# A change to a kernel

A Trainium2 kernel in raw Bass. Each change is traced through the code before it is run; then its result is given, and at the end why.

## The inputs

From the reference program:

~~~python
kernel_name = 'mk_flamingo_gated_d1_seqx_r8_41ea64'
~~~

The reference program's inputs, by name, type and shape:

~~~text
x: float32 [64, 64, 256]
ctx_2048: float32 [64, 64, 256]
mask_1xSxS2_ff0: float32 [1, 64, 64]
g_xattn: float32 [1]
g_ffn: float32 [1]
L0_xattn_Wq: float32 [256, 2048]
L0_xattn_bq: float32 [2048]
L0_xattn_Wk: float32 [256, 512]
L0_xattn_bk: float32 [512]
L0_xattn_Wv: float32 [256, 512]
L0_xattn_bv: float32 [512]
L0_xattn_Wo: float32 [2048, 256]
L0_xattn_qn_w: float32 [128]
L0_xattn_kn_w: float32 [128]
L0_ffn_gate_w: float32 [8, 256]
L0_ffn_expert_fc1: float32 [8, 176, 256]
L0_ffn_expert_fc2: float32 [8, 176, 256]
L0_ffn_expert_proj: float32 [8, 256, 176]
L0_ffn_shared_fc1: float32 [704, 256]
L0_ffn_shared_fc2: float32 [704, 256]
L0_ffn_shared_proj: float32 [256, 704]
L0_ffn_shared_gate_w: float32 [1, 256]
~~~

## The kernel

This version passes the check below. Parts that the changes do not touch are left out, as marked.

~~~python
from contextlib import ExitStack
import numpy as np
import concourse.bass as bass
from concourse import mybir
F32 = mybir.dt.float32
F32R = mybir.dt.float32r
F16 = mybir.dt.float16
BF16 = mybir.dt.bfloat16
U32 = mybir.dt.uint32
I32 = mybir.dt.int32
ACT = mybir.ActivationFunctionType
ALU = mybir.AluOpType
AX = mybir.AxisListType
P = 128
C = 256
KC = C // P
HD = 128
NH = 16
NKV = 4
GQ = NH // NKV
SEQ = 64
BANK = 512
Q8 = 8
QF = NH * HD
KVF = NKV * HD
# ... lines 26 to 28 left out
NE = 8
F_SHARED = 704
F_MOE = 176
SH_CHUNKS = -(-F_SHARED // P)
SH_TAIL = F_SHARED - (SH_CHUNKS - 1) * P
RAW_CHUNKS = 4
HALF_ROWS = P // 2
GROUP = 512
GT = GROUP // P
# ... lines 38 to 42 left out
    eng.matmul(out, stat_hi, mov_lo, start=False, stop=False)
    return eng.matmul(out, stat_lo, mov_hi, start=False, stop=last)
# ... lines 45 to 50 stand in the diff
    return bank.rearrange("p (m f) -> p m f", m=2 * KC), dst[:, c, :, :]
def attention_pass(nc, ins, kept, scratch):
    x_tok = ins["x"].rearrange("b s c -> (b s) c")
    ctx_tok = ins["ctx"].rearrange("b s c -> (b s) c")
    T = x_tok.shape[0] // P
    x1_dram, x2h_dram, x2l_dram = scratch["x1"], scratch["x2h"], scratch["x2l"]
    x2_dram, sorted_x = scratch["x2"], scratch["sorted_x"]
    ident, logits = kept["ident"], kept["logits"]
    ZP = 96
    ZC = sorted_x.shape[0] * C // (T * ZP)
    with ExitStack() as es:
        def sb(name, shape, dt=F32):
            return es.enter_context(nc.sbuf_tensor(name, shape, dt))
        def sem(name):
# ... lines 65 to 71 stand in the diff
        gate_rows = sb("gate_rows", [NE + 1, C])
        gate_t = sb("gate_t", [P, KC, NE + 1])
# ... lines 74 to 87 left out
        qk = sb("qk", [P, QF + KVF])
        sq_junk = sb("sq_junk", [P, QF + KVF], BF16)
# ... lines 90 to 92 left out
        v32 = sb("v32", [P, KVF])
        v_own = sb("v_own", [P, 2, 2, KVF], F32R)
# ... lines 95 to 108 left out
        zeros = sb("zeros", [ZP, ZC])
# ... lines 110 to 129 left out
        proj_done = sem("proj_done")
# ... lines 131 to 149 left out
        raw_fc_in, cleared, x1_out, x2_out = kept["raw_fc_in"], kept["cleared"], kept["x1_out"], kept["x2_out"]
        prep_turned, prep_high, prep_low = kept["prep_turned"], kept["prep_high"], kept["prep_low"]
# ... lines 152 to 158 stand in the diff
        bank_of = (4, 0, 1, 2, 3, 4)
        FIRST_ORDER = (0, 1, 2, 5, 3, 4)
        def weight_piece(w, col, h, l):
            rows = w.rearrange("(k p) n -> p k n", p=P)
            return (h[:, :, col:col + BANK], l[:, :, col:col + BANK], rows[:, :, col % QF:col % QF + BANK])
# ... lines 164 to 166 left out
        wo_rows = ins["Wo"].rearrange("(h p) n -> p h n", p=P)
        pieces = [own_columns(ins["Wk"], 0, wkv_h, wkv_l), weight_piece(ins["Wq"], 0, wq_h, wq_l),
                  weight_piece(ins["Wq"], BANK, wq_h, wq_l), own_columns(ins["Wv"], KVF, wkv_h, wkv_l),
                  weight_piece(ins["Wq"], 2 * BANK, wq_h, wq_l), weight_piece(ins["Wq"], 3 * BANK, wq_h, wq_l)]
# ... lines 171 to 204 left out
        def _(sp):
# ... lines 206 to 219 left out
            load_bias(0, ins["bk"], QF)
            load_piece(1)
            load_bias(1, ins["bq"][0:2 * BANK], 0)
# ... lines 223 to 225 left out
            load_bias(2, ins["bv"], QF + KVF)
            load_tile(0, 1, 1)
            load_bias(3, ins["bq"][2 * BANK:QF], 2 * BANK)
            sp.dma_start(mask[0:SEQ, :], ins["mask"][0, :, :]).then_inc(consts_in, 16)
            sp.dma_start(mask[SEQ:P, :], ins["mask"][0, :, :]).then_inc(consts_in, 16)
            for n, w in enumerate((ins["qn"], ins["kn"])):
                sp.dma_start(norm_rows[:, n, :], w.partition_broadcast(P)).then_inc(consts_in, 16)
                sp.dma_start(norm_cols[:, n:n + 1], w.rearrange("(p a) -> p a", a=1)).then_inc(consts_in, 16)
            sp.dma_start(gate_rows[0:NE, :], ins["gate_w"]).then_inc(consts_in, 16)
            sp.dma_start(gate_rows[NE:NE + 1, :], ins["shared_gate_w"]).then_inc(consts_in, 16)
            for n, g in enumerate((ins["g_xattn"], ins["g_ffn"])):
                sp.dma_start(kept["gates"][:, n:n + 1], g.partition_broadcast(P)).then_inc(consts_in, 16)
            def step(k, p, t):
# ... lines 239 to 241 left out
                    load_tile(*at(k, p, 2), t + 2)
                if isinstance(t, int) and t == 0:
# ... lines 244 to 249 stand in the diff
                        for f, w in enumerate((ins["shared_fc1"], ins["shared_fc2"])):
                            sp.dma_start(kept["raw_fc"][0:r, c - RAW_CHUNKS, f, :], w[c * P:c * P + r, :]
                                         ).then_inc(raw_fc_in, 16)
                if isinstance(t, int) and t == T - 2:
                    sp.wait_ge(raw_l, len(pieces))
                    for c in range(RAW_CHUNKS):
                        for f, w in enumerate((ins["shared_fc1"], ins["shared_fc2"])):
                            sp.dma_start(kept["raw_fc"][:, c, f, :], w[c * P:(c + 1) * P, :]).then_inc(raw_fc_in, 16)
                if has(t, 0):
                    sp.dma_start(sorted_x[bass.ds(t * (ZP * ZC // C), ZP * ZC // C), :].rearrange(
                        "(p a) c -> p (a c)", p=ZP), zeros[:, :]).then_inc(cleared, 16)
                    wait_for(sp, x1_ready, t - 1)
                    sp.dma_start(xr[:, p, :], x_tok[bass.ds(t * P, P), :]).then_inc(xr_in[p], 16)
                if has(t, -2):
# ... lines 264 to 268 left out
                    sp.dma_start(x2h_dram[:, :, cols].rearrange("k p n -> p k n"),
                                 x2_h[:, p, :, :].bitcast(F32)).then_inc(x2_out[p], 16)
                    sp.dma_start(x2l_dram[:, :, cols].rearrange("k p n -> p k n"),
                                 x2_l[:, p, :, :].bitcast(F32)).then_inc(x2_out[p], 16)
# ... lines 273 to 344 left out
        def _(act):
# ... lines 346 to 348 left out
            def x_highs(t):
                act.wait_ge(x_turned, t + 1)
                wait_for(act, proj_done, t * 6)
# ... lines 352 to 380 left out
            def step(k, p, t):
# ... lines 382 to 387 left out
                if drain:
                    act.wait_ge(proj_done, 6 * T)
# ... lines 390 to 405 left out
                if has(t, -2):
# ... lines 407 to 411 left out
                    wait_for(act, x2_out[p], pk * 32)
# ... lines 413 to 472 left out
                if first:
                    act.activation(tanh_g[:, :], kept["gates"][:, :], ACT.Tanh).then_inc(gates_done, 1)
            turns(step)(act)
        @block.vector
        def _(dve):
# ... lines 478 to 508 left out
            def add_bias(t, j):
                dve.wait_ge(proj_done, t * 6 + nth(t, j))
# ... lines 511 to 517 left out
                dst = v32[:, :] if j == 5 else qk[:, col:col + BANK]
# ... lines 519 to 539 left out
            dve.memset(zeros[:, :], 0.0).then_inc(zeros_ready, 1)
# ... lines 541 to 582 left out
            def shared_low(n):
                dve.wait_ge(prep_high, n + 1)
                view, high = up_view(work[:, up_bank[n], :], w12_h, n)
                dve.tensor_tensor(up_view(work[:, up_bank[n], :], w12_l, n)[1], view, high, ALU.subtract
                                  ).then_inc(prep_low, 1)
# ... lines 588 to 685 left out
        def _(pe):
            def turn_tile(p, t):
                pe.wait_ge(xn_ready, t + 1)
                for s, src in enumerate((xn[:, :], ct[:, p, :])):
                    for kc in range(KC):
                        at_ = (s * KC + kc) * P
                        ins_ = pe.transpose(turn[:, 1, at_:at_ + P], src[:, kc * P:kc * P + P], ident[:, :])
                ins_.then_inc(x_turned, 1)
            def project(t, j):
# ... lines 695 to 705 left out
                src = 1 if j in (0, 5) else 0
# ... lines 707 to 712 left out
                ins_.then_inc(proj_done, 1)
            def turn_heads(j):
                col = QF if j == 0 else (j - 1) * BANK
                bank = j % 2
# ... lines 717 to 720 left out
            def scores(t, u):
                for pair in range(GQ):
                    h = u * Q8 + 2 * pair
                    g = h // GQ
                    for b in range(2):
                        own = slice(b * SEQ, b * SEQ + SEQ)
                        at_ = (2 * pair + b) * SEQ
# ... lines 728 to 763 left out
            def turn_up(c):
                r = min(P, F_SHARED - c * P)
                for m in range(2 * KC):
                    f, kc = m // KC, m % KC
                    at_ = m * P if r == P else kc * P + f * HALF_ROWS
                    ins_ = pe.transpose(work[:, up_bank[c], at_:at_ + r],
                                        kept["raw_fc"][0:r, c % RAW_CHUNKS, f, kc * P:(kc + 1) * P], ident[0:r, 0:r])
# ... lines 771 to 782 left out
            def step(k, p, t):
# ... lines 784 to 786 left out
                if drain:
                    pe.wait_ge(raw_fc_in, RAW_CHUNKS * 32)
                    pe.wait_ge(proj_taken, 6 * T)
                    for n in range(3):
                        turn_up(n)
# ... lines 792 to 798 stand in the diff
                        turn_probs(t - 1, 0)
                    if has(t, 0):
                        project(t, j)
                    if j == 2 and has(t, -2):
                        pe.wait_ge(xn2_ready, t - 1)
                        for kc in range(KC):
                            ins_ = pe.transpose(yb[:, C + kc * P:C + kc * P + P], xn2[:, p, kc * P:kc * P + P], ident[:, :])
# ... lines 806 to 810 left out
                for u in range(2):
# ... lines 812 to 815 left out
                    if u == 1 and has(t, -2):
                        pe.wait_ge(x2_split, t - 1)
                        for kc in range(KC):
                            ins_ = pe.matmul(yb[:, 0:NE + 1], x2t[:, kc, :], gate_t[:, kc, :],
                                             start=(kc == 0), stop=(kc == KC - 1))
                        ins_.then_inc(lg_done, 1)
                    if has(t, -1):
# ... lines 823 to 825 left out
                        elif u == 0:
                            pe.wait_ge(s_taken, t * 2)
                            pe.wait_ge(prep_low, 2)
# ... lines 829 to 852 left out
def ffn_pass(nc, ins, kept, scratch, out):
    T = kept["logits"].shape[1]
    NG = T // GT
    x1_dram, x2h_dram, x2l_dram = scratch["x1"], scratch["x2h"], scratch["x2l"]
    x2_dram, sorted_x, sorted_y, part_dram = scratch["x2"], scratch["sorted_x"], scratch["sorted_y"], scratch["part"]
    out_tok = out.rearrange("b s c -> (b s) c")
    ident, logits, tanh_g = kept["ident"], kept["logits"], kept["tanh_g"]
    NB = sorted_x.shape[0] // P
    FA, FB = P, F_MOE - P
    F2 = 2 * F_MOE
    HALF = P // 2
    FULL = SH_CHUNKS - 1
    assert SH_TAIL == HALF and FB <= HALF
    BEFORE = NG - 4
# ... lines 867 to 870 left out
    with ExitStack() as es:
        def sb(name, shape, dt=F32):
            return es.enter_context(nc.sbuf_tensor(name, shape, dt))
        def sem(name):
            return es.enter_context(nc.semaphore(name))
        w12_h, w12_l = shared_up(kept["early_w"])
        W12 = SH_CHUNKS * 2 * KC * P
        wp_h = kept["early_w"][:, 2 * W12:2 * W12 + SH_CHUNKS * C].rearrange("p (c n) -> p c n", c=SH_CHUNKS)
# ... lines 879 to 883 left out
        ep_h = ex_all[:, 2 * EX_FC:2 * EX_FC + EX_P].rearrange("p (s n) -> p s n", s=2)
        ep_l = ex_all[:, 2 * EX_FC + EX_P:].rearrange("p (s n) -> p s n", s=2)
# ... lines 886 to 894 stand in the diff
        hit, left = (work2[:, i * T * NE:(i + 1) * T * NE].rearrange("p (t e) -> p t e", e=NE) for i in range(2))
        before = [sb(f"before{i}", [P, T // 2 + T, NE]) for i in range(2)]
# ... lines 897 to 902 left out
        slot = sb("slot", [P, 2, T], U32)
        n_blocks, start_row = sb("n_blocks", [P, NE]), sb("start_row", [P, NE])
# ... lines 905 to 913 stand in the diff
        act_s = sb("act_s", [P, 2, GROUP])
        hid = sb("hid", [P, 2, GROUP])
        hid_h, hid_l = sb("hid_h", [P, 2, GROUP], F32R), sb("hid_l", [P, 2, GROUP], F32R)
        XR = 4
        xrow = sb("xrow", [P, XR, C])
        xb = raw_p[:, 0:4 * C].rearrange("p (m b c) -> p m b c", m=2, b=2)
        yb_sb = raw_p[:, 4 * C:8 * C].rearrange("p (m b c) -> p m b c", m=2, b=2)
        silu_b = raw_p[:, 8 * C:8 * C + 2 * F_MOE].rearrange("p (b c) -> p b c", b=2)
# ... lines 922 to 925 left out
        ht_l = hid_l[:, :, 0:2 * P].rearrange("p m (b f) -> p m b f", b=2)
        ps = es.enter_context(nc.psum_tensor("ps", [P, 8, BANK], F32))
# ... lines 928 to 934 stand in the diff
        route = sem("route")
        route_exp, gate_exp = sem("route_exp"), sem("gate_exp")
# ... lines 937 to 939 left out
        xrow_out = kept["xrow_out"]
        xg_in = [sem(f"xg_in{i}") for i in range(2)]
# ... lines 942 to 955 left out
        y_in = kept["y_in"]
        prep = [("fc", c) for c in range(SH_CHUNKS)]
        prep += [("proj", (c, c + 1)) for c in range(0, SH_CHUNKS, 2)]
        ex_prep = [(e, kind) for e in range(NE) for kind in range(KC + 1)]
        beside = {(2 + m // 2 // SH_CHUNKS, m // 2 % SH_CHUNKS): (m, m + 1) for m in range(0, len(ex_prep), 2)}
        gather_order = [n for pair in zip(range(BEFORE, NG), range(BEFORE)) for n in pair]
        own_tiles, older_tiles = {4: (0, 1), 5: (2, 3)}, {1: (0, 1), 2: (2, 3)}
        order = gather_order[:-2] + [BEFORE - 1, NG - 1]
        jobs = [(n, x1_dram, part_dram, n % 2) for n in range(BEFORE)]
        jobs += [(n, x1_dram if n >= BEFORE else part_dram, out_tok, i % 4) for i, n in enumerate(order)]
        job_of = {n: BEFORE + i for i, n in enumerate(order)}
# ... lines 967 to 970 left out
        def rows_of_hidden(c):
# ... lines 972 to 978 stand in the diff
                if m < FULL:
                    views.append((bank[:, i * C:(i + 1) * C], dst[:, m, :]))
                else:
                    tail = bank[0:HALF, i * C:(i + 1) * C]
                    views.append((tail, dst[HALF:P, m, :] if low else dst[0:HALF, m, :]))
                    if not low:
                        views.append((tail, dst[HALF:P, m, :]))
            return views
        def ex_views(m, low):
            e, kind = ex_prep[m]
            bank = ps[:, PREP + m % 2, :]
            if kind < KC:
                return [(bank[:, 0:F2], (e12_h, e12_l)[low][:, kind, e * F2:(e + 1) * F2])]
            dst = (ep_h, ep_l)[low]
            views = [(bank[0:r, s * C:(s + 1) * C], dst[0:r, s, e * C:(e + 1) * C]) for s, r in ((0, FA), (1, FB))]
            if not low:
                views.append((bank[0:FB, C:2 * C], ep_h[HALF:HALF + FB, 1, e * C:(e + 1) * C]))
# ... lines 996 to 1010 left out
        def attention_stored(eng):
            eng.wait_ge(kept["cleared"], 16 * T)
            for p in range(2):
                eng.wait_ge(kept["x1_out"][p], 16 * T)
                eng.wait_ge(kept["x2_out"][p], 16 * T)
        def load_tokens(queue, n):
            cols = slice(n * GROUP, (n + 1) * GROUP)
            if n >= 2:
                queue.wait_ge(h2_done, (n - 1) * SH_CHUNKS)
            for dst, src in ((xg_h, x2h_dram), (xg_l, x2l_dram)):
                queue.dma_start(dst[:, n % 2, :, :].bitcast(F32), src[:, :, cols].rearrange("k p n -> p k n")
                                ).then_inc(xg_in[n % 2], 16)
        def load_job(queue, j):
            n, src, _, buf = jobs[j]
# ... lines 1025 to 1028 left out
            queue.dma_start(xy_of[buf], src[n * GROUP:(n + 1) * GROUP, :].rearrange("(j p) c -> p j c", p=P)
# ... lines 1030 to 1032 left out
        def store_job(queue, j):
            n, src, dst, buf = jobs[j]
            if src is part_dram:
                queue.wait_ge(finished, (n + 1) * GT)
            else:
                queue.wait_ge(sh_taken, (n + 1) * GT)
            queue.dma_start(dst[n * GROUP:(n + 1) * GROUP, :].rearrange("(j p) c -> p j c", p=P), xy_of[buf]
                            ).then_inc(xy_out[buf], 16)
        def store_half(queue, j, half):
            n, src, dst, buf = jobs[j]
            done = finished if src is part_dram else sh_taken
            queue.wait_ge(done, n * GT + half * 2 + 2)
            row = (n * GT + half * 2) * P
            queue.dma_start(dst[row:row + 2 * P, :].rearrange("(j p) c -> p j c", p=P),
                            xy_of[buf][:, half * 2:half * 2 + 2, :]).then_inc(xy_out[buf], 16)
        def load_fc(queue, c):
            if c >= RAW:
                queue.wait_ge(prep_turned, c - RAW + 1)
            for f, w in enumerate((ins["shared_fc1"], ins["shared_fc2"])):
                queue.dma_start(raw_fc[0:rows_of(c), c % RAW, f, :], w[c * P:c * P + rows_of(c), :]
                                ).then_inc(fc_in[c % RAW], 16)
        def fetch_expert(queue, e):
            for f, w in enumerate((ins["expert_fc1"], ins["expert_fc2"])):
                queue.dma_start(raw_ex[:, e % 2, 0, f, :], w[e, 0:FA, :]).then_inc(ex_in[e % 2], 16)
                queue.dma_start(raw_ex[0:FB, e % 2, 1, f, :], w[e, FA:F_MOE, :]).then_inc(ex_in[e % 2], 16)
        block = es.enter_context(nc.Block())
        @block.sync
        def _(sp):
            def load_rows(t):
# ... lines 1062 to 1070 stand in the diff
            fetch_expert(sp, 1)
            for t in range(XR):
                load_rows(t)
            for kc in range(KC):
                sp.dma_start(raw_ep[:, kc, :].rearrange("p (e f) -> p e f", e=NE),
                             ins["expert_proj"][:, kc * P:(kc + 1) * P, :].rearrange("e p f -> p e f")
                             ).then_inc(ep_in, 16)
            load_tokens(sp, 1)
# ... lines 1079 to 1089 left out
            def step(k, q, m):
# ... lines 1091 to 1093 left out
                if isinstance(m, int) and m == 1:
                    store_job(sp, BEFORE - 1)
                if isinstance(m, int) and m == PAIRS - 2:
                    load_tokens(sp, BEFORE + 1)
# ... lines 1098 to 1123 left out
        def _(pool):
# ... lines 1125 to 1130 left out
            pool.memset(ones[:, :], 1.0).then_inc(consts_made, 1)
# ... lines 1132 to 1149 left out
            for n in gather_order:
                for t in range(n * GT, (n + 1) * GT):
                    for s in range(2):
                        pool.indirect_dma_start(picked[:, t, s, :], None, sorted_y,
                                                bass.IndirectOffsetOnAxis(ap=slot[:, s, t:t + 1], axis=0)
                                                ).then_inc(y_in[NG if n == BEFORE - 1 and t >= (n + 1) * GT - 2 else n], 16)
        @block.scalar
        def _(act):
# ... lines 1158 to 1203 left out
            def step(k, q, m):
                if there(m, 0):
                    act.wait_ge(xb_turned, m + 1)
                    wait_for(act, up_done, m * 2 - 2)
                    act.activation(xbt_h[:, q, :, :], ps[:, 0, :].rearrange("p (b c) -> p b c", b=2), ACT.Copy
                                   ).then_inc(xb_high, 1)
                if there(m, 1):
                    for b in range(2):
                        act.wait_ge(up_done, m * 2 + (b - 1))
                        wait_for(act, b_hidden, m * 2 + (b - 3))
                        act.activation(silu_b[:, b, :], ps[:, 2 + b, 0:F_MOE], ACT.Silu).then_inc(b_silu, 1)
                if there(m, 2):
                    act.wait_ge(b_turned, m - 1)
                    wait_for(act, b_done, m - 3)
                    act.activation(ht_h[:, q, :, :], ps[:, 4, :].rearrange("p (b c) -> p b c", b=2), ACT.Copy
                                   ).then_inc(b_high, 1)
                if there(m, 3):
                    act.wait_ge(b_done, m - 2)
                    wait_for(act, b_out[1 - q], uses(k, q, 2, 3) * 16)
                    act.activation(yb_sb[:, 1 - q, :, :], ps[:, 5, :].rearrange("p (b c) -> p b c", b=2), ACT.Copy
                                   ).then_inc(b_taken, 1)
            pair_steps(step, 2, 2)(act)
            for n in range(BEFORE, NG):
                group(n)
        @block.vector
        def _(dve):
# ... lines 1230 to 1235 left out
            c = SH_CHUNKS - 1
            zeros = [wp_l[0:HALF, c, :].bitcast(F32)]
# ... lines 1238 to 1245 stand in the diff
            wide = lambda t: t.unsqueeze(2).broadcast_to([P, T, NE])
            rank = kept["rank"][:, :].unsqueeze(1).broadcast_to([P, T, NE])
# ... lines 1248 to 1259 left out
                link(dve.tensor_reduce(col["top2"][:, :], left[:, :, :], AX.X, ALU.max))
            def both_hits():
# ... lines 1262 to 1268 stand in the diff
                elif n == 2:
                    without_first()
                elif n == 3:
                    find(left[:, :, :], col["top2"])
# ... lines 1273 to 1287 stand in the diff
                link(dve.reciprocal(col["sig"][:, :], col["sinv"][:, :]))
                link(dve.tensor_scalar(sgate[:, :], col["sig"][:, :], tanh_g[:, 1:2], None, ALU.mult))
# ... lines 1290 to 1296 left out
                link(dve.tensor_tensor(gain[:, 1, :], gain[:, 0, :], col["second"][:, :], ALU.mult))
            own = ps[:, PREP, 0:T * NE].rearrange("p (t e) -> p t e", e=NE)
# ... lines 1299 to 1304 stand in the diff
                link(dve.tensor_tensor(before[1 - i][:, T // 2:, :], a[:, T // 2:, :],
                                       a[:, T // 2 - reach:T // 2 - reach + T, :], ALU.add))
# ... lines 1307 to 1314 left out
            def start_rows():
                link(dve.tensor_copy(blocks[0][:, NE // 2:], n_blocks[:, :]))
                reach, i = 1, 0
                while reach < NE:
                    a = blocks[i]
                    link(dve.tensor_tensor(blocks[1 - i][:, NE // 2:], a[:, NE // 2:],
                                           a[:, NE // 2 - reach:NE // 2 - reach + NE], ALU.add))
                    reach, i = reach * 2, 1 - i
# ... lines 1323 to 1335 left out
            def experts_of_blocks():
                link(dve.tensor_tensor(of_block[:, :, :], block_no[:, :].unsqueeze(2).broadcast_to([P, NB, NE - 1]),
                                       ends[:, 0:NE - 1].unsqueeze(1).broadcast_to([P, NB, NE - 1]), ALU.is_ge))
                link(dve.tensor_reduce(expert_f[:, :], of_block[:, :, :], AX.X, ALU.add))
# ... lines 1340 to 1357 stand in the diff
                    shared_gates()
                    experts_of_blocks()
                elif (n, c) == (0, 5):
# ... lines 1361 to 1366 left out
            def add_picked(n, tiles):
# ... lines 1368 to 1370 left out
                dve.wait_ge(y_in[n], (GT if n == BEFORE - 1 else 2 * GT) * 16)
                if n == BEFORE - 1 and GT - 1 in tiles:
                    dve.wait_ge(y_in[NG], GT * 16)
                for s in range(2):
                    for i in tiles:
                        t = n * GT + i
# ... lines 1377 to 1381 left out
                            ins_.then_inc(picked_step, 1)
                        else:
# ... lines 1384 to 1389 stand in the diff
                    dve.wait_ge(h2_done, m + 1)
                    dve.wait_ge(silu_done, m + 1)
# ... lines 1392 to 1394 left out
                    dve.tensor_tensor(hid[rows, c % 2, :], ps[rows, straight, :], act_s[rows, c % 2, :], ALU.mult
# ... lines 1396 to 1399 left out
                    for m in beside.get((n, c), ()):
                        dve.wait_ge(ex_high, m + 1)
                        for (src, lo), (_, hi) in zip(ex_views(m, 1), ex_views(m, 0)):
                            ins_ = dve.tensor_tensor(lo, src, hi, ALU.subtract)
                        ins_.then_inc(ex_low, 1)
                    if n > BEFORE and c in older_tiles:
                        add_picked(n - BEFORE - 1, older_tiles[c])
                    if n >= BEFORE and c == 4:
                        add_picked(n, own_tiles[c])
                low(n, SH_CHUNKS - 1)
                if n >= BEFORE:
                    add_picked(n, own_tiles[SH_CHUNKS - 1])
                if n == NG - 1:
                    add_picked(BEFORE - 1, (0, 1))
                if n != BEFORE - 1:
                    close(n, j)
                if n == NG - 1:
                    add_picked(BEFORE - 1, (2, 3))
            def close(n, j):
                xy_n = xy_of[jobs[j][3]]
                loaded(dve, j)
                if n >= BEFORE:
                    dve.wait_ge(second_step, (n - BEFORE + 1) * GT)
                dve.wait_ge(h_through, (n + 1) * SH_CHUNKS)
                for i in range(GT):
                    dve.scalar_tensor_tensor(
                        xy_n[:, i, :], ps[:, ACC + i // 2, (i % 2) * C:(i % 2 + 1) * C],
                        sgate[:, n * GT + i:n * GT + i + 1], xy_n[:, i, :], ALU.mult, ALU.add
                    ).then_inc(sh_taken, 1)
            for n in range(BEFORE):
                group(n, n)
            def step(k, q, m):
                if there(m, 0):
                    dve.wait_ge(xb_high, m + 1)
                    dve.tensor_tensor(xbt_l[:, q, :, :], ps[:, 0, :].rearrange("p (b c) -> p b c", b=2),
                                      xbt_h[:, q, :, :], ALU.subtract).then_inc(xb_low, 1)
                if isinstance(m, int) and m == 1:
                    close(BEFORE - 1, BEFORE - 1)
                if there(m, 1):
                    wait_for(dve, b_turned, m - 2)
                    for b in range(2):
                        dve.wait_ge(b_silu, m * 2 + (b - 1))
                        dve.tensor_tensor(hb_tok[:, 1 - q, b, 0:F_MOE], ps[:, 2 + b, F_MOE:F2], silu_b[:, b, :], ALU.mult)
                        dve.tensor_tensor(hb_tok[:, 1 - q, b, P + HALF:P + HALF + FB], ps[:, 2 + b, F_MOE + P:F2],
                                          silu_b[:, b, P:F_MOE], ALU.mult).then_inc(b_hidden, 1)
                if there(m, 2):
                    turned = ps[:, 4, :].rearrange("p (b c) -> p b c", b=2)
# ... lines 1447 to 1451 left out
            for n in range(BEFORE, NG):
# ... lines 1453 to 1465 stand in the diff
                pe.wait_ge(hits_ready, 1)
                pe.wait_ge(consts_made, 4)
                hits = hit[:, :, :].rearrange("p t e -> p (t e)")
                pe.matmul(ps[:, PREP, 0:T * NE], ones[:, :], hits, start=True, stop=True)
# ... lines 1470 to 1477 stand in the diff
                        continue
                    for kc in range(KC):
                        ins_ = three_products(pe, ps[:, 2 * (c % 2) + f, :], w12_h[:, c, f * KC + kc, :],
                                              w12_l[:, c, f * KC + kc, :], xg_h[:, n % 2, kc, :], xg_l[:, n % 2, kc, :],
                                              kc == 0, kc == KC - 1)
# ... lines 1483 to 1488 stand in the diff
                    pe.wait_ge(b_low, PAIRS)
                    pe.wait_ge(b_taken, PAIRS)
                for j in range(GT):
                    dst = ps[:, ACC + j // 2, (j % 2) * C:(j % 2 + 1) * C]
                    cols = slice(j * P, (j + 1) * P)
                    pe.matmul(dst, hid_h[:, c % 2, cols], wp_h[:, c, :], start=c == 0 and j % 2 == 0, stop=False,
                              skip_group_check=True)
                    ins_ = pe.matmul(dst, hid_h[:, c % 2, cols], wp_l[:, c, :], start=False, stop=c == FULL,
                                     skip_group_check=True)
                    if c < FULL:
                        ins_ = pe.matmul(dst, hid_l[:, c % 2, cols], wp_h[:, c, :], start=False, stop=False,
                                         skip_group_check=True)
                ins_.then_inc(h_through, 1)
            def turn_expert(m):
# ... lines 1503 to 1507 left out
                bank = ps[:, PREP + m % 2, :]
                if kind < KC:
                    pe.wait_ge(ex_in[e % 2], (e // 2 + 1) * 64)
                    for f in range(2):
                        for s, r in ((0, FA), (1, FB)):
                            ins_ = pe.transpose(bank[:, f * F_MOE + s * FA:f * F_MOE + s * FA + r],
                                                raw_ex[0:r, e % 2, s, f, kind * P:(kind + 1) * P], ident[0:r, 0:r])
                else:
                    pe.wait_ge(ep_in, 32)
                    for s, r in ((0, FA), (1, FB)):
                        for kc in range(KC):
                            f0 = e * F_MOE + s * FA
                            ins_ = pe.transpose(bank[0:r, s * C + kc * P:s * C + (kc + 1) * P],
                                                raw_ep[:, kc, f0:f0 + r], ident[:, :])
# ... lines 1522 to 1532 stand in the diff
                        down(n - 1, SH_CHUNKS - 2)
# ... lines 1534 to 1539 left out
            for n in range(BEFORE):
# ... lines 1541 to 1549 left out
            def step(k, q, m):
                if q == 0:
                    load_experts(k, m)
                if there(m, 0):
                    pe.wait_ge(xb_in[q % 2], uses(k, q, PE_PAIRS, 0) * 16 + 16)
                    wait_for(pe, xb_low, m)
                    for b in range(2):
                        for kc in range(KC):
                            ins_ = pe.transpose(ps[:, 0, b * C + kc * P:b * C + (kc + 1) * P],
                                                xb[:, q % 2, b, kc * P:(kc + 1) * P], ident[:, :])
                    ins_.then_inc(xb_turned, 1)
                if isinstance(m, int) and m < 2:
                    down(BEFORE - 1, SH_CHUNKS - 2 + m)
# ... lines 1563 to 1573 left out
                if there(m, 2):
                    if isinstance(m, int) and m == 2:
                        pe.wait_ge(sh_taken, BEFORE * GT)
                    pe.wait_ge(b_hidden, m * 2 - 2)
                    wait_for(pe, b_low, m - 2)
                    for b in range(2):
                        for i in range(2):
                            at_ = b * 2 * P + i * P
# ... lines 1582 to 1586 left out
                if there(m, 3):
# ... lines 1588 to 1590 left out
                    for b in range(2):
                        cols = bass.ds(experts[0][2 * q + b] * C, C)
                        dst = ps[:, 5, b * C:(b + 1) * C]
                        tail = ht_h[:, r, b, P:2 * P]
                        three_products(pe, dst, ht_h[:, r, b, 0:P], ht_l[:, r, b, :], ep_h[:, 0, cols],
                                       ep_l[:, 0, cols], True, False)
                        pe.matmul(dst, tail, ep_h[:, 1, cols], start=False, stop=False)
                        ins_ = pe.matmul(dst, tail, ep_l[:, 1, cols], start=False, stop=True)
# ... lines 1599 to 1601 left out
            for n in range(BEFORE, NG):
                group(n)
def flamingo_block(nc, x, ctx_2048, mask, g_xattn, g_ffn, Wq, bq, Wk, bk, Wv, bv, Wo, qn_w, kn_w, gate_w,
                   expert_fc1, expert_fc2, expert_proj, shared_fc1, shared_fc2, shared_proj, shared_gate_w, out):
    B, S, _ = x.shape
    N = B * S
    ins = dict(x=x, ctx=ctx_2048, mask=mask, g_xattn=g_xattn, g_ffn=g_ffn, Wq=Wq, bq=bq, Wk=Wk, bk=bk, Wv=Wv,
               bv=bv, Wo=Wo, qn=qn_w, kn=kn_w, gate_w=gate_w, expert_fc1=expert_fc1, expert_fc2=expert_fc2,
               expert_proj=expert_proj, shared_fc1=shared_fc1, shared_fc2=shared_fc2, shared_proj=shared_proj,
               shared_gate_w=shared_gate_w)
    scratch = dict(
        x1=nc.dram_tensor("x1_scratch", [N, C], F32, kind="Internal").ap(),
        x2h=nc.dram_tensor("x2h_scratch", [KC, P, N], F32, kind="Internal").ap(),
        x2l=nc.dram_tensor("x2l_scratch", [KC, P, N], F32, kind="Internal").ap(),
# ... lines 1616 to 1620 left out
    with ExitStack() as es:
        kept = {name: es.enter_context(nc.sbuf_tensor(name, shape, F32)) for name, shape in (
            ("ident", [P, P]), ("logits", [P, N // P, NE + 1]), ("gates", [P, 2]), ("tanh_g", [P, 2]),
            ("rank", [P, NE]), ("raw_fc", [P, RAW_CHUNKS, 2, C]))}
# ... lines 1625 to 1630 stand in the diff
        kept["xrow_out"] = [es.enter_context(nc.semaphore(f"xrow_out{i}")) for i in range(4)]
        attention_pass(nc, ins, kept, scratch)
        ffn_pass(nc, ins, kept, scratch, out)
# ... lines 1634 to 1638 left out
def kernel(**inputs):
# ... lines 1640 to 1649 left out
    for i, (shape, dtype) in enumerate(_OUTS):
# ... lines 1651 to 1655 left out
~~~

## The check

Each version is built for the chip and then run in the instruction-level simulator with its race detector on. The run must end, and the outputs must be finite and agree with the reference within bounds. A version can fail by a data race, a semaphore race, a deadlock, NaN or inf, wrong values, a read of memory that it has not written, or a refusal by the build. The simulator fills memory that was never written with NaN and refuses most reads of bytes that still belong to an earlier tile.

## Change 1, to the kernel above

~~~diff
--- before.py
+++ after.py
@@ -45,6 +45,12 @@
 def shared_up(early_w):
     n = SH_CHUNKS * 2 * KC * P
     return [early_w[:, i * n:(i + 1) * n].rearrange("p (c m f) -> p c m f", c=SH_CHUNKS, m=2 * KC) for i in range(2)]
+def early_proj(stage):
+    return stage[:, 0:KC * F_SHARED].rearrange("p (k f) -> p k f", k=KC)
+def token_buffers(early_kv):
+    n = 2 * KC * GROUP
+    return [early_kv[:, i * n:(i + 1) * n].rearrange("p (b k n) -> p b k n", b=2, k=KC) for i in range(2)]
+EARLY_LOADS = SH_CHUNKS * 2 + 3
 def up_view(bank, dst, c):
     if c == SH_CHUNKS - 1:
         return bank[:, 0:KC * P].rearrange("p (k f) -> p k f", k=KC), dst[:, c, 0:KC, :]
@@ -65,7 +71,8 @@
             return es.enter_context(nc.semaphore(name))
         wq_h, wq_l = (kept["early_w"][:, i * KC * QF:(i + 1) * KC * QF].rearrange("p (k n) -> p k n", k=KC)
                       for i in range(2))
-        wkv_h, wkv_l = sb("wkv_h", [P, KC, 2 * KVF], F32R), sb("wkv_l", [P, KC, 2 * KVF], F32R)
+        wkv_h, wkv_l = (kept["early_kv"][:, i * KC * 2 * KVF:(i + 1) * KC * 2 * KVF].rearrange("p (k n) -> p k n", k=KC)
+                        for i in range(2))
         wo_h, wo_l = sb("wo_h", [P, NH, C], F32R), sb("wo_l", [P, NH, C], F32R)
         bias = sb("bias", [P, QF + 2 * KVF])
         mask = sb("mask", [P, SEQ])
@@ -152,7 +159,7 @@
         w12_h, w12_l = shared_up(kept["early_w"])
         up_bank = (0, 1, 4, 0, 1, 2)
         half = KC * BANK
-        stage = es.enter_context(nc.sbuf_tensor("stage", [P, QF], F32))
+        stage = kept["stage"]
         raw_fc = kept["raw_fc"][:, :, :, :].rearrange("p r f c -> p (r f c)")
         slots = [stage[:, 0:half], stage[:, half:], raw_fc[:, 0:half], raw_fc[:, half:], qk[:, half:QF]]
         ACT_NORM = 3
@@ -244,6 +251,14 @@
                     for n in range(WO_FIRST, len(pieces)):
                         load_piece(n)
                 if isinstance(t, int) and t == T:
+                    sp.wait_ge(proj_done, 6 * T)
+                    sp.dma_start(early_proj(kept["stage"]), ins["shared_proj"].rearrange("(k p) f -> p k f", p=P)
+                                 ).then_inc(raw_fc_in, 16)
+                    for parity in range(2):
+                        sp.wait_ge(x2_out[parity], GT // 2 * 32)
+                    for dst, src in zip(token_buffers(kept["early_kv"]), (x2h_dram, x2l_dram)):
+                        sp.dma_start(dst[:, 0, :, :].bitcast(F32), src[:, :, 0:GROUP].rearrange("k p n -> p k n")
+                                     ).then_inc(raw_fc_in, 16)
                     for c in range(RAW_CHUNKS, SH_CHUNKS):
                         sp.wait_ge(prep_turned, c - RAW_CHUNKS + 1)
                         r = min(P, F_SHARED - c * P)
@@ -792,7 +807,7 @@
                 if end:
                     for n in range(3, SH_CHUNKS):
                         if n == RAW_CHUNKS:
-                            pe.wait_ge(raw_fc_in, SH_CHUNKS * 32)
+                            pe.wait_ge(raw_fc_in, EARLY_LOADS * 16)
                         turn_up(n)
                 for j in FIRST_ORDER if first else range(6):
                     if j == 5 and has(t, -1):
@@ -886,9 +901,9 @@
         picked = ex_all[:, 0:T * 2 * C].bitcast(F32).rearrange("p (t s c) -> p t s c", t=T, s=2)
         raw_fc, RAW = kept["raw_fc"], RAW_CHUNKS
         raw_ex = raw_fc[:, :, :, :].rearrange("p (r s) f c -> p r s f c", s=2)
-        raw_p = sb("raw_p", [P, KC * (F_SHARED + NE * F_MOE)])
-        raw_sp = raw_p[:, 0:KC * F_SHARED].rearrange("p (k f) -> p k f", k=KC)
-        raw_ep = raw_p[:, KC * F_SHARED:].rearrange("p (k f) -> p k f", k=KC)
+        raw_p = sb("raw_p", [P, KC * NE * F_MOE])
+        raw_sp = early_proj(kept["stage"])
+        raw_ep = raw_p[:, :].rearrange("p (k f) -> p k f", k=KC)
         small = [P, T, NE]
         weight, pick1, pick2, place = (sb(n, small) for n in ("weight", "pick1", "pick2", "place"))
         work2 = sb("work2", [P, 2 * T * NE])
@@ -905,9 +920,9 @@
         of_block = work2[:, 0:NB * (NE - 1)].rearrange("p (b e) -> p b e", e=NE - 1)
         expert_f = sb("expert_f", [P, NB])
         expert = sb("expert", [P, LAG + NB], I32)
-        below, ones = sb("below", [P, P]), sb("ones", [P, P])
+        below, ones = (kept["stage"][:, KC * F_SHARED + i * P:KC * F_SHARED + (i + 1) * P] for i in range(2))
         row_steps, block_no = sb("row_steps", [P, T]), sb("block_no", [P, NB])
-        xg_h, xg_l = sb("xg_h", [P, 2, KC, GROUP], F32R), sb("xg_l", [P, 2, KC, GROUP], F32R)
+        xg_h, xg_l = token_buffers(kept["early_kv"])
         xy = sb("xy", [P, 2, GT, C])
         xy_of = [xy[:, 0, :, :], xy[:, 1, :, :]]
         xy_of += [raw_fc[:, 2 * i:2 * i + 2, :, :].rearrange("p r f c -> p (r f) c") for i in range(2)]
@@ -928,7 +943,7 @@
         ACC, PREP = 4, 6
         fc_in = [sem(f"fc_in{i}") for i in range(RAW)]
         ex_in = [sem(f"ex_in{i}") for i in range(2)]
-        sp_in, ep_in = sem("sp_in"), sem("ep_in")
+        ep_in = sem("ep_in")
         zeroed, consts_made = sem("zeroed"), sem("consts_made")
         prep_turned, prep_high, prep_low = kept["prep_turned"], kept["prep_high"], kept["prep_low"]
         ex_turned, ex_high, ex_low = sem("ex_turned"), sem("ex_high"), sem("ex_low")
@@ -972,7 +987,7 @@
             return slice(0, P) if c < FULL else slice(HALF, P)
         def prep_views(n, low):
             kind, c = prep[n]
-            bank = ps[:, 4 + n - SH_CHUNKS, :]
+            bank = ps[:, 3 + n - SH_CHUNKS, :]
             dst = (wp_h, wp_l)[low]
             views = []
             for i, m in enumerate(c):
@@ -1062,9 +1077,7 @@
                 if t >= XR:
                     sp.wait_ge(xrow_out[t % XR], t // XR * 32)
                 sp.dma_start(xrow[:, t % XR, :], x2_dram[t * P:(t + 1) * P, :]).then_inc(xrow_in[t % XR], 16)
-            sp.dma_start(raw_sp, ins["shared_proj"].rearrange("(k p) f -> p k f", p=P)).then_inc(sp_in, 16)
             attention_stored(sp)
-            load_tokens(sp, 0)
             load_job(sp, 0)
             sp.wait_ge(prep_turned, SH_CHUNKS)
             fetch_expert(sp, 0)
@@ -1238,8 +1251,6 @@
             zeros += [hb_tok[:, m, :, F_MOE:2 * P] for m in range(2)]
             zeros += [b[:, 0:T // 2, :] for b in before] + [b[:, 0:NE // 2] for b in blocks]
             zeros += [expert[:, 0:LAG].bitcast(F32)]
-            for z in zeros:
-                dve.memset(z, 0.0).then_inc(zeroed, 1)
             for e in range(NE):
                 dve.memset(kept["rank"][:, e:e + 1], float(NE - e)).then_inc(zeroed, 1)
             n_zeroed = len(zeros) + NE
@@ -1262,7 +1273,7 @@
                 dve.tensor_tensor(hit[:, :, :], pick1[:, :, :], pick2[:, :, :], ALU.add).then_inc(hits_ready, 1)
             def picks(n):
                 if n == 0:
-                    dve.wait_ge(zeroed, n_zeroed)
+                    dve.wait_ge(zeroed, NE)
                     find(expert_logits, col["top1"])
                 elif n == 1:
                     choose(pick1)
@@ -1273,15 +1284,15 @@
                 elif n == 4:
                     choose(pick2)
                     both_hits()
-            for n in range(3):
+            for n in range(5):
                 picks(n)
+            for z in zeros:
+                dve.memset(z, 0.0).then_inc(zeroed, 1)
             for n in range(SH_CHUNKS, len(prep)):
                 dve.wait_ge(prep_high, n + 1)
                 for (src, low), (_, high) in zip(prep_views(n, 1), prep_views(n, 0)):
                     ins_ = dve.tensor_tensor(low, src, high, ALU.subtract)
                 ins_.then_inc(prep_low, 1)
-            picks(3)
-            picks(4)
             def shared_gates():
                 dve.wait_ge(gate_exp, 1)
                 link(dve.tensor_scalar(col["sinv"][:, :], col["sig"][:, :], 1.0, None, ALU.add))
@@ -1299,6 +1310,7 @@
             under = ps[:, PREP + 1, 0:T * NE].rearrange("p (t e) -> p t e", e=NE)
             def take_counts():
                 dve.wait_ge(counted, 1)
+                dve.wait_ge(zeroed, n_zeroed)
                 link(dve.tensor_copy(before[0][:, T // 2:, :], own))
             def add_tiles(reach, i):
                 a = before[i]
@@ -1340,18 +1352,9 @@
                 dve.tensor_copy(expert[:, LAG:LAG + NB], expert_f[:, :]).then_inc(experts_ready, 1)
             def routing(n, c):
                 if (n, c) == (0, 0):
-                    take_counts()
-                    add_tiles(1, 0)
-                    add_tiles(2, 1)
-                elif (n, c) == (0, 1):
-                    add_tiles(4, 0)
-                    add_tiles(8, 1)
-                    add_tiles(16, 0)
                     count_blocks()
-                elif (n, c) == (0, 2):
                     start_rows()
                     places()
-                elif (n, c) == (0, 3):
                     place_of(0, pick1)
                     slots()
                 elif (n, c) == (0, 4):
@@ -1384,6 +1387,9 @@
                             ins_.then_inc(second_step if n >= BEFORE else finished, 1)
                 steps_done[0] += len(tiles)
             steps_done = [0]
+            take_counts()
+            for i, reach in enumerate((1, 2, 4, 8, 16)):
+                add_tiles(reach, i % 2)
             def group(n, j):
                 for c in range(SH_CHUNKS):
                     m = n * SH_CHUNKS + c
@@ -1453,13 +1459,13 @@
                 group(n, job_of[n])
         @block.tensor
         def _(pe):
-            pe.wait_ge(sp_in, 16)
+            pe.wait_ge(kept["raw_fc_in"], EARLY_LOADS * 16)
             for n in range(SH_CHUNKS, len(prep)):
                 for i, m in enumerate(prep[n][1]):
                     r = rows_of(m)
                     for kc in range(KC):
                         at_ = i * C + kc * P
-                        ins_ = pe.transpose(ps[0:r, 4 + n - SH_CHUNKS, at_:at_ + P], raw_sp[:, kc, m * P:m * P + r],
+                        ins_ = pe.transpose(ps[0:r, 3 + n - SH_CHUNKS, at_:at_ + P], raw_sp[:, kc, m * P:m * P + r],
                                             ident[:, :])
                 ins_.then_inc(prep_turned, 1)
             def count_hits():
@@ -1470,8 +1476,10 @@
                 pe.matmul(ps[:, PREP + 1, 0:T * NE], below[:, :], hits, start=True, stop=True).then_inc(counted, 1)
             def up(n, c, parts=(0, 1)):
                 m = n * SH_CHUNKS + c
-                if c == 0 and 0 in parts:
-                    pe.wait_ge(xg_in[n % 2], (n // 2 + 1) * 32)
+                if c == 0 and 0 in parts and n > 0:
+                    pe.wait_ge(xg_in[n % 2], ((n + 1) // 2) * 32)
+                if (n, c) == (0, 1):
+                    pe.wait_ge(prep_low, SH_CHUNKS + 1)
                 wait_for(pe, h_done, m - 1)
                 for f, done in enumerate((h1_done, h2_done) if c < FULL else (h2_done,)):
                     if f not in parts:
@@ -1483,6 +1491,9 @@
                     ins_.then_inc(done, 1)
             def down(n, c):
                 pe.wait_ge(hid_low, n * SH_CHUNKS + (c + 1))
+                if (n, c) == (0, 0):
+                    pe.wait_ge(prep_low, len(prep))
+                    pe.wait_ge(zeroed, NE + 3)
                 if c == 0:
                     wait_for(pe, sh_taken, n * GT)
                 if (n, c) == (BEFORE, 0):
@@ -1522,11 +1533,10 @@
                 ins_.then_inc(ex_turned, 1)
             def group(n):
                 for c in range(SH_CHUNKS):
-                    up(n, c, (1,) if (n, c) == (BEFORE, 0) else (0, 1))
                     if (n, c) == (0, 0):
-                        pe.wait_ge(prep_low, len(prep))
-                        pe.wait_ge(zeroed, 4)
+                        up(n, c, (0,))
                         count_hits()
+                    up(n, c, (1,) if c == 0 and n in (0, BEFORE) else (0, 1))
                     for m in beside.get((n, c), ()):
                         turn_expert(m)
                     if c == 0 and n not in (0, BEFORE):
@@ -1625,6 +1635,8 @@
         kept.update({name: es.enter_context(nc.semaphore(name)) for name in ("raw_fc_in", "cleared")})
         kept.update({name: [es.enter_context(nc.semaphore(f"{name}{i}")) for i in range(2)]
                      for name in ("x1_out", "x2_out")})
+        kept["stage"] = es.enter_context(nc.sbuf_tensor("stage", [P, QF], F32))
+        kept["early_kv"] = es.enter_context(nc.sbuf_tensor("early_kv", [P, 2 * KC * 2 * KVF], F32R))
         kept["early_w"] = es.enter_context(nc.sbuf_tensor("early_w", [P, 2 * KC * QF], F32R))
         kept.update({name: es.enter_context(nc.semaphore(name)) for name in ("prep_turned", "prep_high", "prep_low")})
         kept["y_in"] = [es.enter_context(nc.semaphore(f"y_in{i}")) for i in range(N // P // GT + 1)]
~~~

### Trace

1. The hunks, in order:
 - New helpers `early_proj`, `token_buffers`, and `EARLY_LOADS` = 6*2+3 = 15.
 - `wkv_h`/`wkv_l` become views of `kept["early_kv"]`; `stage` becomes a kept tensor.
 - SP, at `t == T`, gains a `proj_done` wait, a shared_proj load into `stage`, waits on both `x2_out`, and two token loads into `early_kv`. All three loads increment `raw_fc_in`.
 - PE's late wait on `raw_fc_in` goes from 192 to 240.
 - `raw_p` shrinks; `raw_sp`, `below`, `ones` and `xg_*` become views; `sp_in` is dropped.
 - The prep banks move from 4..6 to 3..5.
 - DVE: picks run earlier, the zero memsets move after them, and counting moves ahead of `group`.
 - PE: `up`, `down` and `group` get new waits and order.
 - `stage` and `early_kv` are allocated in `kept`.

2. Sizes. `early_kv` holds 2*KC*2*KVF = 4096 elements. The weight views use 2*(2*1024) = 4096, and the token views use 2*(2*2*512) = 4096. `stage` holds 2048: shared_proj takes 2*704 = 1408, and `below` and `ones` end at 1664. `raw_p` holds 2*8*176 = 2816, and its last alias ends at 8*256+352 = 2400. All fit. The moved tensors are mostly relocations.

3. Does the shared_proj load overwrite staged weights still to be read? At `t == T-2` SP passed `sp.wait_ge(raw_l, len(pieces))`, so the weight pieces were split before that. Do the token loads overwrite `wkv_*` too early? `sp.wait_ge(proj_done, 6 * T)` stands before them, and all projections have finished reading by then. Both overwrites are ordered.

4. Are the token sources stored? Group 0 is tiles 0..3, two per parity, each tile giving two 16-increments: 64 = `GT // 2 * 32`. Could a later tile's store fill that count? ACT has `wait_for(act, x2_out[p], pk * 32)` before reusing a parity, which puts tile p+4 behind the earlier stores. The stores to `x2h`/`x2l` were also issued many steps before T. This read closes.

5. Now the count on `raw_fc_in`. At `t == T-2`, SP issues 4 chunks * 2 = 8 loads, in total 128. PE in its drain step does

 `pe.wait_ge(raw_fc_in, RAW_CHUNKS * 32)`

 that is 128, then `turn_up(0)`, which reads `kept["raw_fc"][0:r, 0, f, ...]`. Before the change, what could increment the semaphore next? Only the chunk 4 load, behind `sp.wait_ge(prep_turned, 1)`. That point follows `turn_up(0)`, hence PE's wait. So 128 could only mean those eight loads.

6. After the change, the shared_proj load increments the same semaphore before any `prep_turned` wait. Its guard is `sp.wait_ge(proj_done, 6 * T)`. The last `proj_done` increment comes from PE's `project` of tile T-1, which PE issues before the drain step. So once the last projection completes, SP may issue the load while PE has not yet passed its wait for 128. The next two loads wait only on `x2_out` at 64, long since met. Thus three further loads, 48 counts, may join.

7. Is it otherwise ensured that the first eight loads have completed before SP issues the new one? SP's printed waits on this path are `raw_l`, `proj_done`, `x2_out`, and in step the `x1_ready` and similar waits. None waits on `raw_fc_in`. PE does not read `raw_fc` before its drain, so `proj_done` carries no news of those loads. Some lines of SP's step (239 to 241) are left out; what shows of them is a tile load.

8. Could one issuing queue supply the order? The Trainium skill's DMA page says completion is not FIFO per issuing engine, and that two DMAs in flight on one semaphore can pass a count before the earlier one has landed. Concretely, seven `raw_fc` loads (112) plus shared_proj (16), or partial engine increments of all nine, reach 128 while part of `raw_fc` is outstanding. PE's wait can therefore be met by different increments, and `turn_up(0)` is no longer ordered after its data. In time the eight loads are two steps old, so values would probably be right; the ordering is nonetheless missing.

9. The later wait of 240: 8 + 3 + 4 loads = 15, all of them, so it is unambiguous. In the second pass, `kept["raw_fc_in"]` at 240 covers both token and shared_proj data.

10. `xg_in` counts: n=1 waits (2//2)*32 = 32, n=2 waits (3//2)*32 = 32 on parity 0, whose first load there is now group 2's; n=3 waits 64. These match with group 0 removed.

11. PSUM. Prep n = 6, 7, 8 uses banks 3, 4, 5. `up(0, 0)` uses banks 0 and 1; `up(0, 1)` uses 2 and 3 behind `prep_low` >= 7, which is prep 6's subtraction. `down(0, 0)` uses banks 4 and 5 behind `prep_low` >= 9. `count_hits` writes banks 6 and 7, which prep no longer touches, so dropping its `prep_low` wait is harmless.

12. `zeroed`: DVE now increments 8 times for rank, then for zeros in list order; the first is the tail of `wp_l`, and the next two are `hb_tok`. `down` waits 11, covering them. `take_counts` waits for `n_zeroed` before reading `before`. These increments all come from one FIFO engine, so thresholds are unambiguous.

13. Cycle check: PE runs the prep transposes, `up(0, 0, (0,))`, then `count_hits` waiting for `hits_ready`. DVE produces that in `picks(4)` before its prep subtractions and before `take_counts` waits `counted`. PE's part needs no `hid_low` first. No cycle shows; ACT's left-out order is not settled here.

14. Weighing: the one finding is step 6, present on every run as a missing order regardless of timing. A matching unordered read of `raw_fc` by PE follows from it, but the semaphore fault is met at the wait itself. The forecast is that the race detector will refuse the wait of 128 on `raw_fc_in` as a semaphore race, with a data race on `raw_fc` as the second possibility.

Verdict before the run: it fails with a semaphore race (chance of passing: 10 in 100).

### Result

The version failed with a semaphore race.

~~~text
SemaphoreRace: PE (I-4197) waits for semaphore $100 raw_fc_in >= 128, which can be met by SP (I-220) (incremented it to 16), SP (I-221) (incremented it to 32), SP (I-222) (incremented it to 48), SP (I-223) (incremented it to 64), SP (I-224) (incremented it to 80), SP (I-225) (incremented it to 96), SP (I-226) (incremented it to 112), SP (I-227) (incremented it to 128) and also by SP (I-223) (incremented it to 64), SP (I-224) (incremented it to 80), SP (I-225) (incremented it to 96), SP (I-226) (incremented it to 112), SP (I-227) (incremented it to 128), SP (I-247) (incremented it to 144), SP (I-250) (incremented it to 160), SP (I-251) (incremented it to 176): on hardware the wait may pass after either.
~~~

## Trying a fix

Steps 6 to 8 found this: I-220 to I-227 are the eight `raw_fc` loads reaching 128, and I-247, I-250 and I-251 the early loads reaching 176. PE's wait at I-4197 needs those three ordered after the counted eight, which SP can supply before issuing them.

~~~diff
--- before.py
+++ after.py
@@ -253,4 +253,5 @@
                 if isinstance(t, int) and t == T:
                     sp.wait_ge(proj_done, 6 * T)
+                    sp.wait_ge(raw_fc_in, RAW_CHUNKS * 32)
                     sp.dma_start(early_proj(kept["stage"]), ins["shared_proj"].rearrange("(k p) f -> p k f", p=P)
                                  ).then_inc(raw_fc_in, 16)
~~~

SP now sees all eight loads complete at 128 before any early load can increment, so PE's 128 has one meaning; SP's own wait is equally closed. The eight loads are already issued at `t == T - 2`, so no wait cycle arises, and the total stays 240. The remaining risk is a second fault hidden behind this one, in the reordered second pass or in left-out ACT lines. Chance of passing: 83 in 100.

The patched version passed the check.

The run confirms that one SP wait for 128, set before the three early loads, closes the race, and that no second fault showed; the patched version was not run on a chip. The patch cures the fault and keeps every load of the change in its place. SP gives up only issuing them while the eight loads are in flight. "needs those three ordered after the counted eight" is too strict: ordering them after PE's wait would also do.

## Why change 1 failed

An increment that a wait did not count is safe if it is ordered after the wait or after the increments that the wait counted. The increments of the three early loads were ordered after neither PE's wait for 128 nor the eight loads that it counted. The rule rests on DMA completion not being FIFO per issuing engine, from the Trainium skill's DMA page. Before the change the later loads stood behind `prep_turned`, likely raised after `turn_up(0)`, though that line is left out. On a chip PE could transpose `raw_fc` bytes not yet landed.

The trace in hindsight. The forecast was right. Steps 5 to 8 decided it. Step 8's mix of seven `raw_fc` loads and shared_proj is a sound one; the message shows a wider one, five old and three new.

Step 5 places the `prep_turned` increment after `turn_up(0)`, though that line is left out, and step 7 rests partly on lines 239 to 241. The message confirms the missing order. The patched version keeps all the edits that steps 3, 4 and 10 to 13 weigh, the early loads in their first place included, so its pass settles their doubts for the simulator, as a whole and not hunk by hunk.

To carry over. When DMA loads are added to a semaphore that already has a lower-threshold wait, check that each new load is issued only after that wait has passed or after the loads it counts have completed, because loads in flight can complete in any order and fill the count.
